# A change to a kernel

A Trainium2 kernel in raw Bass for eight cores. Each change is traced through the code before it is run; then its result is given, and at the end why.

## The inputs

From the reference program:

~~~python
kernel_name = 'mk_seq_preln_d1_jaxref_1024_773b11'
def setup_inputs(seed: int = 0):
    np.random.seed(seed)
    _w = jnp.asarray
    def _L0_attn_setup():
        import jax, jax.numpy as jnp
        import numpy as np
        key = jax.random.key(seed)
        ks = jax.random.split(key, 5)
        B, T, D = (4, 4096, 1024)
        x = jax.random.normal(ks[0], (B, T, D), dtype=jnp.float32)
        Wqkv = jax.random.normal(ks[1], (D, 3 * D), dtype=jnp.float32) * D ** (-0.5)
        bqkv = jax.random.normal(ks[2], (3 * D,), dtype=jnp.float32) * 0.02
        Wout = jax.random.normal(ks[3], (D, D), dtype=jnp.float32) * D ** (-0.5)
        bout = jax.random.normal(ks[4], (D,), dtype=jnp.float32) * 0.02
        return {'x': x, 'Wqkv': Wqkv, 'bqkv': bqkv, 'Wout': Wout, 'bout': bout}
    _L0_attn_in = _L0_attn_setup()
    def _L0_ffn_setup():
        import jax, jax.numpy as jnp
        import numpy as np
        LN_EPS = 1e-05
        def layer_norm(x, g, b):
            mu = jnp.mean(x, axis=-1, keepdims=True)
            var = jnp.mean(jnp.square(x - mu), axis=-1, keepdims=True)
            return (x - mu) * jax.lax.rsqrt(var + LN_EPS) * g + b
        def ternary_quant(w):
            scale = 1.0 / jnp.clip(jnp.mean(jnp.abs(w)), 1e-05)
            wq = jnp.clip(jnp.round(w * scale), -1.0, 1.0) / scale
            return w + jax.lax.stop_gradient(wq - w)
        key = jax.random.key(seed)
        ks = jax.random.split(key, 3)
        dim, hidden = (1024, 4096)
        B, S = (8, 1024)
        x = jax.random.normal(ks[0], (B, S, dim), dtype=jnp.float32)
        w1 = jax.random.normal(ks[1], (hidden, dim), dtype=jnp.float32) * 0.02
        w2 = jax.random.normal(ks[2], (dim, hidden), dtype=jnp.float32) * 0.02
        return {'x': x, 'ln1_g': jnp.ones((dim,), jnp.float32), 'ln1_b': jnp.zeros((dim,), jnp.float32), 'w1': w1, 'b1': jnp.zeros((hidden,), jnp.float32), 'ln2_g': jnp.ones((hidden,), jnp.float32), 'ln2_b': jnp.zeros((hidden,), jnp.float32), 'w2': w2, 'b2': jnp.zeros((dim,), jnp.float32)}
    _L0_ffn_in = _L0_ffn_setup()
    _d = {
        "L0_attn_x": _L0_attn_in["x"],
        "L0_attn_Wqkv": _L0_attn_in["Wqkv"],
        "L0_attn_bqkv": _L0_attn_in["bqkv"],
        "L0_attn_Wout": _L0_attn_in["Wout"],
        "L0_attn_bout": _L0_attn_in["bout"],
        "L0_ffn_ln1_g": _L0_ffn_in["ln1_g"],
        "L0_ffn_ln1_b": _L0_ffn_in["ln1_b"],
        "L0_ffn_w1": _L0_ffn_in["w1"],
        "L0_ffn_b1": _L0_ffn_in["b1"],
        "L0_ffn_ln2_g": _L0_ffn_in["ln2_g"],
        "L0_ffn_ln2_b": _L0_ffn_in["ln2_b"],
        "L0_ffn_w2": _L0_ffn_in["w2"],
        "L0_ffn_b2": _L0_ffn_in["b2"],
    }
    _x0 = _d["L0_attn_x"]
    _d["L0_attn_x"] = jax.random.normal(jax.random.fold_in(jax.random.key(seed), 1), (8, 4096, 1024), dtype=_x0.dtype)
    del _x0
    return _d
~~~

## The kernel

This version passes the check below. Parts that the changes do not touch are left out, as marked.

~~~python
import numpy as np
import ml_dtypes
from contextlib import ExitStack
import concourse.bass as bass
import concourse.mybir as mybir
from concourse.bass_utils import run_bass_kernel_spmd
F32 = mybir.dt.float32
BF16 = mybir.dt.bfloat16
FP8 = mybir.dt.float8e4
I8 = mybir.dt.int8
AF = mybir.ActivationFunctionType
ALU = mybir.AluOpType
AX = mybir.AxisListType
D = 1024
H = 4096
E3 = 3 * D
EPS = 1e-5
C_BQ = 0
C_G1 = 8
C_B1L = 16
C_B1F = 24
C_G2 = 56
C_B2L = 88
N_COLS = 120
NQ1 = 20
NK = 4
class Sem:
    def __init__(self, nc, es, name):
        self.h = es.enter_context(nc.semaphore(name))
        self.name = name
        self.n = 0
    def inc(self, inst, k=1):
        inst.then_inc(self.h, k)
        self.n += k
        return inst
def build_program(T):
    NT = T // 128
    NG = NT // 4
    nc = bass.Bass("TRN2", target_bir_lowering=False)
    x_d = nc.dram_tensor("x", [T, D], F32, kind="ExternalInput").ap()
    wqkv_d = nc.dram_tensor("wqkv", [D, E3], F32, kind="ExternalInput").ap()
    wout_d = nc.dram_tensor("wout", [D, D], F32, kind="ExternalInput").ap()
    w1t_d = nc.dram_tensor("w1t", [D, H], F32, kind="ExternalInput").ap()
    w2t_d = nc.dram_tensor("w2t", [H, D], F32, kind="ExternalInput").ap()
    cols_d = nc.dram_tensor("cols", [128, N_COLS], F32, kind="ExternalInput").ap()
    bkv_d = nc.dram_tensor("bkv", [1, 2 * D], F32, kind="ExternalInput").ap()
    bout_d = nc.dram_tensor("bout", [1, D], F32, kind="ExternalInput").ap()
    b2_d = nc.dram_tensor("b2", [1, D], F32, kind="ExternalInput").ap()
    out_d = nc.dram_tensor("out", [T, D], F32, kind="ExternalOutput").ap()
    x2_d = nc.dram_tensor("x2scr", [T, D], F32, kind="Internal").ap()
    zs_d = nc.dram_tensor("zscr", [4 * 128, 8 * 512], BF16, kind="Internal").ap()
# ... lines 52 to 57 left out
    def sb(name, shape, dtype):
        return es.enter_context(nc.sbuf_tensor(name, shape, dtype))
    with nc.sbuf_tensor("z1T", [128, 8 * T], BF16) as z1T:
# ... lines 61 to 70 left out
    cols = sb("cols_sb", [128, N_COLS], F32)
# ... lines 72 to 75 left out
    kvc = sb("kvc", [128, 16], F32)
# ... lines 77 to 81 left out
    def sbA(name, shape, dtype):
        return esA.enter_context(nc.sbuf_tensor(name, shape, dtype))
# ... lines 84 to 87 left out
    with nc.sbuf_tensor("kb4", [128, 4 * D], F32) as kb4:
# ... lines 89 to 93 left out
    with nc.sbuf_tensor("brow", [1, 2 * D], F32) as brow:
# ... lines 95 to 102 left out
    def sbB(name, shape, dtype):
        return esB.enter_context(nc.sbuf_tensor(name, shape, dtype))
    w1q = sbB("w1q", [128, 8 * H], FP8)
    w2q = sbB("w2q", [128, 32 * D], FP8)
    sbB("pad_wq", [128, 8 * D], BF16)
    wout = sbB("wout_sb", [128, 8 * D], BF16)
    sbB("pad_xr", [128, 4 * D], F32)
    wst2 = sbB("wst2", [128, 3 * 512], F32)
# ... lines 111 to 118 left out
    def sbC(name, shape, dtype):
        return esC.enter_context(nc.sbuf_tensor(name, shape, dtype))
# ... lines 121 to 136 left out
    tps = p1.enter_context(nc.psum_tensor("tps", [128, D], BF16))
    mis = p1.enter_context(nc.psum_tensor("mis", [128, 512], F32))
    kvps = [p1.enter_context(nc.psum_tensor(f"kvps{i}", [128, D], F32)) for i in range(3)]
    p1.close()
    p2 = ExitStack()
    q0ps = p2.enter_context(nc.psum_tensor("q0ps", [128, 512], F32))
    p2.enter_context(nc.psum_tensor("pad_mis2", [128, 512], F32))
    q1ps = p2.enter_context(nc.psum_tensor("q1ps", [128, 512], F32))
    zps = p2.enter_context(nc.psum_tensor("zps", [128, 1024], BF16))
    patt = [p2.enter_context(nc.psum_tensor(f"patt{i}", [128, D], F32)) for i in range(2)]
# ... lines 147 to 149 left out
    y1p0 = p3.enter_context(nc.psum_tensor("y1p0", [128, 512], F32))
    p3.enter_context(nc.psum_tensor("pad_mis3", [128, 512], F32))
    y1p1 = p3.enter_context(nc.psum_tensor("y1p1", [128, 512], F32))
    y2x = p3.enter_context(nc.psum_tensor("y2x", [128, 512], F32))
    y2p = [p3.enter_context(nc.psum_tensor(f"y2p{i}", [128, D], F32)) for i in range(2)]
    p3.close()
    y1p = [y1p0, y1p1]
    def S(name):
        return Sem(nc, es, name)
    xl = [S(f"xl{i}") for i in range(4)]
    wl = [S(f"wl{i}") for i in range(4)]
    w2l = [S(f"w2l{i}") for i in range(3)]
    x2s = [S(f"x2s{i}") for i in range(4)]
    x2l = [S(f"x2l{i}") for i in range(4)]
    ost = [S(f"ost{i}") for i in range(4)]
    kwl = [S(f"kwl{i}") for i in range(8)]
    vwl = [S(f"vwl{i}") for i in range(8)]
    wql = S("wql"); wol = [S(f"wol{i}") for i in range(2)]
    idl = S("idl"); coll = S("coll"); bkl = S("bkl"); bkm = S("bkm"); bkd = S("bkd"); boutl = S("boutl")
    b2l = S("b2l"); sell = S("sell")
    cini = S("cini"); gbd = S("gbd")
    bnd = S("bnd"); lsd = S("lsd"); h1d = S("h1d"); tpd = S("tpd"); hev = S("hev")
    kvm = S("kvm"); kve = S("kve"); knd = S("knd"); pd = S("pd"); acd = S("acd")
    wca = S("wca"); mrd = S("mrd"); mmm = S("mmm"); msc = S("msc"); q1d = S("q1d")
    kvf = S("kvf"); kvr = S("kvr")
    qmm = S("qmm"); qrd = S("qrd"); nad = S("nad"); qnm = S("qnm"); qns = S("qns")
    atm = S("atm"); xbd = S("xbd"); x2d = S("x2d"); rsd = S("rsd"); r2d = S("r2d"); z1d = S("z1d"); zpm = S("zpm")
    zev = S("zev"); q2d = S("q2d")
    y1d = S("y1d"); gld = S("gld"); sqd = S("sqd"); aqd = S("aqd"); h4d = S("h4d"); asd = S("asd")
    smm = S("smm"); vr2 = S("vr2"); sd2 = S("sd2"); y2d = S("y2d"); od = S("od")
    zst = [S(f"zst{i}") for i in range(4)]
    zld = [S(f"zld{i}") for i in range(4)]
    td = S("td"); ssd = S("ssd"); y2r = S("y2r")
    xb2 = S("xb2"); csm = S("csm"); rwd = S("rwd"); bcm = S("bcm"); cbd = S("cbd")
    wseq = [("m1", i) for i in range(32)] + [("m2", i) for i in range(18)]
    for i in range(14):
        wseq.append(("q1", i))
        wseq.append(("m2", 18 + i))
    wseq += [("q1", i) for i in range(14, NQ1)]
    NW = len(wseq)
# ... lines 190 to 197 left out
    STEP_M2 = wstep[m2_last] + 1
    assert wstep[q1_first] >= STEP_M1 + 3 and STEP_M2 + 1 < NT
    N1H = 2 * (32 - NQ1)
    NH = N1H + 2 * 32
    halves = [list(range(3 * t, min(3 * t + 3, NH))) for t in range(NT)]
    assert 3 * (NT - 2) >= NH
    def w1_src(i):
        c, qd = i // 4, i % 4
        return w1t_d[c * 128:(c + 1) * 128, qd * 1024:(qd + 1) * 1024]
    def w2_src(r):
        return w2t_d[r * 128:(r + 1) * 128, :]
    def w1_dst(i):
        c, qd = i // 4, i % 4
        return w1q[:, c * H + qd * 1024:c * H + (qd + 1) * 1024]
    def wslot(s):
        return wst[:, s * 1024:(s + 1) * 1024]
    def w2slot(h):
        return wst2[:, (h % 3) * 512:(h % 3 + 1) * 512]
    def half_src(h):
        if h < N1H:
            i, hh = NQ1 + h // 2, h % 2
            return w1_src(i)[:, hh * 512:(hh + 1) * 512]
        r, hh = (h - N1H) // 2, h % 2
        return w2_src(r)[:, hh * 512:(hh + 1) * 512]
    def half_dst(h):
        if h < N1H:
            i, hh = NQ1 + h // 2, h % 2
            return w1_dst(i)[:, hh * 512:(hh + 1) * 512]
        k = h - N1H
        return w2blk(k // 2, k % 2)
    def xslot(n):
        return xr[:, (n % 4) * D:(n % 4 + 1) * D]
    def x2slot(t):
        return x2r[:, (t % 4) * D:(t % 4 + 1) * D]
    def rows(dram, t):
        return dram[t * 128:(t + 1) * 128, :]
    def qblock(s, e, i):
        r, k = (e // 2, i) if s % 2 == 0 else (i, e // 2)
        o = r * 1024 + (e % 2) * 512 + k * 128
        return qT[:, o:o + 128]
    def qchunk(s, e):
        q4 = qT[:, :].rearrange("p (r k) -> p r k", r=4)
        if s % 2 == 0:
            return q4[:, e // 2, (e % 2) * 512:(e % 2 + 1) * 512]
        o = (e % 2) * 512 + (e // 2) * 128
        return q4[:, :, o:o + 128]
    def qpsum(s, e):
        if s == 0 and 2 <= e < 6:
            return patt[(e - 2) // 2][:, (e % 2) * 512:(e % 2 + 1) * 512]
        return qps[e % 2][:, :]
# ... lines 248 to 250 left out
    def kbuf(j):
        return kb4[:, j * D:(j + 1) * D] if j < NK else kb[:, :]
    def zslot(g):
        return g if g < 4 else 2 + g % 2
    def zgroup(slot):
        return z1T[:, slot * 4096:(slot + 1) * 4096]
    def ztile(n):
        zg = zgroup(n // 4).rearrange("p (c t) -> p c t", c=8)
        return zg[:, :, (n % 4) * 128:(n % 4 + 1) * 128]
    def zblock(n, c):
        o = (n // 4) * 4096 + c * 512 + (n % 4) * 128
        return z1T[:, o:o + 128]
    def zmoving(slot, c):
        return z1T[:, slot * 4096 + c * 512:slot * 4096 + (c + 1) * 512]
    def w2blk(r, hh):
        o = hh * 16384 + r * 512
        return w2q[:, o:o + 512]
    def hq(j, i):
        return h4T[:, :].rearrange("p (r t) -> p r t", r=32)[
            :, 16 * j:16 * j + 16, 256 * i:256 * i + 256]
    def s3d(st):
        return st[:, :].rearrange("p (r t) -> p r t", r=16)
    def left(p, r, u):
        o = u * 128
        if p in (1, 2):
            o += ((p - 1) * 16 + r) * 512
            return h4T[:, o:o + 128]
        if p in (4, 7):
            o += 256 + ((16 if p == 4 else 0) + r) * 512
            return h4T[:, o:o + 128]
        st = {3: s4t, 5: s1t, 6: s2t}[p]
        return st[:, r * 256 + o:r * 256 + o + 128]
    def right(p, r):
        if p == 1:
            return w2blk(r, 0)
        if p == 2:
            return w2blk(16 + r, 0)
        if p == 3:
            return w2blk(16 + r, 1)
        tw = {4: t4w, 5: t1w, 6: t2w, 7: t3w}[p]
        return tw[:, r * 512:(r + 1) * 512]
    def pbank(p, u):
        if p in (1, 6, 7):
            return y2p[0][:, u * 512:(u + 1) * 512]
        if p in (2, 5, 3):
            return y2p[1][:, u * 512:(u + 1) * 512]
        return y1p1[:, :] if u else y2x[:, :]
# ... lines 298 to 302 left out
    def y2_done(g):
        return 0 if g < 0 else 4 + 14 * g
    def rd_of(g, p, u):
        return 14 * (g - 1) + pseq.index((p, u)) + 1
    def out_order(g):
        return [4 * g + i for i in ((0, 1, 2, 3) if g == 0 else (2, 3, 0, 1))]
    stores = [t for g in range(NG) for t in out_order(g)]
    with es, nc.Block() as block:
        @block.sync
        def _(sy):
            def load_x(n):
                xl[n % 4].inc(sy.dma_start(out=xslot(n), in_=rows(x_d, n % NT)), 16)
            def store_z(g):
                sy.wait_ge(zev.h, 4 * g + 4)
                zst[g - 4].inc(sy.dma_start(out=zs_d[(g - 4) * 128:(g - 3) * 128, :],
                                            in_=zgroup(g)), 16)
# ... lines 319 to 329 left out
            for t in range(NT - 4):
                sy.wait_ge(x2s[t % 4].h, 16 * (t // 4 + 1))
                sy.wait_ge(z1d.h, t + 1)
                load_x(NT + t + 4)
                if t % 4 == 1 and 4 <= t // 4 - 1 < 7:
                    store_z(t // 4 - 1)
            for k in range(4):
# ... lines 337 to 345 left out
            for k, t in enumerate(stores):
# ... lines 347 to 351 left out
                g = k // 4
                if k % 4 == 3 and 1 <= g < 5:
                    sy.wait_ge(y1d.h, 32 * (g + 2))
                    sy.wait_ge(zst[g - 1].h, 16)
# ... lines 356 to 360 left out
        def _(gp):
# ... lines 362 to 368 left out
            def accumulate(u):
                gp.wait_ge(pd.h, u + 1)
                gp.wait_ge(acd.h, u + 1)
                acd.inc(gp.tensor_tensor(out=acc[:, :], in0=acc[:, :], in1=vb[:, :],
                                         op=ALU.add))
            for j in range(NT):
                if j >= 1:
# ... lines 376 to 380 left out
                if j == 20:
                    for c in range(6):
                        wol[0].inc(gp.dma_start(out=wout[:, c * D:(c + 1) * D],
                                                in_=wout_d[c * 128:(c + 1) * 128, :]), 16)
            accumulate(NT - 1)
            gp.wait_ge(acd.h, NT + 1)
            for c in range(6, 8):
                wol[1].inc(gp.dma_start(out=wout[:, c * D:(c + 1) * D],
                                        in_=wout_d[c * 128:(c + 1) * 128, :]), 16)
            def xb(t):
                n = NT + t
                if t == 0:
                    gp.wait_ge(boutl.h, 16)
                gp.wait_ge(xl[n % 4].h, 16 * (n // 4 + 1))
                xbd.inc(gp.tensor_tensor(out=xslot(n), in0=xslot(n), in1=boutb[:, :],
                                         op=ALU.add))
            def norm_add(s, e):
                gp.wait_ge(qrd.h, 8 * s + e + 1)
                b = sq[:, (e % 2) * 512:(e % 2 + 1) * 512]
                if e == 0:
                    if s >= 1:
                        gp.wait_ge(qnm.h, s)
                    nad.inc(gp.tensor_copy(out=nacc[:, :], in_=b))
                else:
                    gp.wait_ge(nad.h, 8 * s + e)
                    nad.inc(gp.tensor_tensor(out=nacc[:, :], in0=nacc[:, :], in1=b,
                                             op=ALU.add))
            for e in range(7):
                norm_add(0, e)
            xb(0)
            norm_add(0, 7)
            for t in range(NT):
                s, i = t // 4, t % 4
                if t + 1 < NT:
                    xb(t + 1)
                if s + 1 < NG:
                    norm_add(s + 1, 2 * i)
                    norm_add(s + 1, 2 * i + 1)
            for g in range(NG):
                for m in range(32):
                    k = 32 * g + m
                    gp.wait_ge(sqd.h, k + 1)
                    a = accq[:, (g % 2) * 512:(g % 2 + 1) * 512]
                    b = sqb[:, (m % 2) * 512:(m % 2 + 1) * 512]
                    if m == 0:
                        if g >= 2:
                            gp.wait_ge(smm.h, g - 1)
                        aqd.inc(gp.tensor_copy(out=a, in_=b))
                    else:
                        gp.wait_ge(aqd.h, k)
                        aqd.inc(gp.tensor_tensor(out=a, in0=a, in1=b, op=ALU.add))
                if g == 0:
                    gp.wait_ge(cbd.h, 2)
                for t in range(4) if g == 0 else ():
                    gp.wait_ge(x2l[t % 4].h, 16 * (t // 4 + 1))
                    xb2.inc(gp.tensor_tensor(out=x2slot(t), in0=x2slot(t),
                                             in1=beta2b[:, :], op=ALU.add))
        @block.scalar
        def _(sc):
            idl.inc(sc.dma_start(out=identb[:, :], in_=ident_d.ap()), 16)
            bkl.inc(sc.dma_start(out=brow[:, :], in_=bkv_d), 16)
            coll.inc(sc.dma_start(out=cols[:, :], in_=cols_d), 16)
            def ln_std(n, tile_scale, tile_bias):
                st = stA[:, (n % 4) * 16:(n % 4 + 1) * 16]
                sc.wait_ge(bnd.h, n + 1)
                lsd.inc(sc.activation(out=st[:, 14:15], in_=st[:, 13:14], func=AF.Sqrt,
                                      scale=tile_scale, bias=tile_bias))
            def load_w(i):
                kind, ch = wseq[i]
                src = w2_src(ch) if kind == "m2" else w1_src(ch)
                wl[i % 4].inc(sc.dma_start(out=wslot(i % 4), in_=src), 16)
            def consume(i):
                kind, ch = wseq[i]
                sc.wait_ge(wl[i % 4].h, 16 * (i // 4 + 1))
                if kind == "q1":
# ... lines 456 to 459 left out
                    wca.inc(sc.activation(out=r8[:, (ch % 2) * 1024:(ch % 2 + 1) * 1024],
                                          in_=wslot(i % 4), func=AF.Identity,
                                          scale=mc[:, 1:2], bias=cst[:, 2:3]))
                else:
                    col = ch if kind == "m1" else 32 + ch
                    wca.inc(sc.activation(out=wslot(i % 4), in_=wslot(i % 4), func=AF.Abs,
                                          accum_out=wpart[:, col:col + 1]))
                if i >= 1 and i + 3 < NW:
                    sc.wait_ge(wca.h, i)
                    load_w(i + 3)
            def h1_norm(n):
                st = stA[:, (n % 4) * 16:(n % 4 + 1) * 16]
                sc.wait_ge(rsd.h, n + 1)
                if n >= 2:
                    sc.wait_ge(tpd.h, n - 1)
                h1d.inc(sc.activation(out=h1[:, (n % 2) * D:(n % 2 + 1) * D], in_=xslot(n),
                                      func=AF.Identity, scale=st[:, 15:16],
                                      bias=st[:, 13:14]))
            def k_norm(j):
                ks = kst[:, (j % 4) * 3:(j % 4 + 1) * 3]
                sc.wait_ge(kve.h, kv_pos[j, 0] + 1)
                sc.activation(out=jk[:, :], in_=kbuf(j), func=AF.Square,
                              accum_out=ks[:, 0:1])
                sc.drain()
                knd.inc(sc.activation(out=ks[:, 1:2], in_=ks[:, 0:1], func=AF.Sqrt))
            sc.wait_ge(cini.h, 1)
            for n in range(2):
# ... lines 487 to 489 left out
            for v in range(2):
                bkd.inc(sc.activation(out=bkvb[:, v * D:(v + 1) * D], in_=kvps[v + 1][:, :],
                                      func=AF.Identity, bias=cst[:, 2:3]))
            ln_std(2, 1.0, cst[:, 0:1])
            h1_norm(2)
# ... lines 495 to 509 left out
            def load_w2(h):
                w2l[h % 3].inc(sc.dma_start(out=w2slot(h), in_=half_src(h)), 16)
            def round2(h):
                sc.wait_ge(w2l[h % 3].h, 16 * (h // 3 + 1))
                if h == N1H:
                    sc.wait_ge(msc.h, 2)
                if h >= 2:
                    sc.wait_ge(q2d.h, h - 1)
                k = 1 if h < N1H else 3
                r2d.inc(sc.activation(out=r82[:, (h % 2) * 512:(h % 2 + 1) * 512],
                                      in_=w2slot(h), func=AF.Identity,
                                      scale=mc[:, k:k + 1], bias=cst[:, 2:3]))
                if h >= 1 and h + 2 < NH:
                    sc.wait_ge(r2d.h, h)
                    load_w2(h + 2)
            def q_chunk(s, e):
                sc.wait_ge(qmm.h, 8 * s + e + 1)
                ps = qpsum(s, e)
                src = ps
                if s == 0 and e == 0:
                    sc.wait_ge(kvr.h, 1)
                    sc.wait_ge(tpd.h, NT)
                if s >= 1:
                    sc.wait_ge(atm.h, 4 * (s - 1) + e // 2 + 1)
                if s % 2 == 1:
                    src = ps.rearrange("p (r k) -> p r k", r=4)
                sc.activation(out=qchunk(s, e), in_=src, func=AF.Identity,
                              scale=kvc[:, e:e + 1], bias=kvc[:, 8 + e:9 + e])
                if s >= 1 or e >= 2:
                    sc.wait_ge(nad.h, 8 * s + e - 1)
                qrd.inc(sc.activation(out=sq[:, (e % 2) * 512:(e % 2 + 1) * 512],
                                      in_=ps, func=AF.Square,
                                      bias=cols[:, C_BQ + e:C_BQ + e + 1]))
            def z1_norm(t):
                st = stA[:, (t % 4) * 16:(t % 4 + 1) * 16]
                sc.wait_ge(rsd.h, NT + t + 1)
                if t == 0:
                    sc.wait_ge(knd.h, NT)
                if t >= 2:
                    sc.wait_ge(zpm.h, t - 1)
                z1d.inc(sc.activation(out=z1[:, (t % 2) * D:(t % 2 + 1) * D],
                                      in_=xslot(NT + t), func=AF.Identity,
                                      scale=st[:, 15:16], bias=st[:, 13:14]))
            def store_x2(t):
                x2s[t % 4].inc(sc.dma_start(out=rows(x2_d, t), in_=xslot(NT + t)), 16)
# ... lines 555 to 559 left out
            for e in range(7):
                q_chunk(0, e)
            for t in range(NT):
                s, i = t // 4, t % 4
                if t == 0:
                    q_chunk(0, 7)
                elif (t - 1) // 4 + 1 < NG:
                    q_chunk((t - 1) // 4 + 1, 2 * ((t - 1) % 4) + 1)
                if t >= 1:
                    ln_std(NT + t - 1, 1.0 + EPS, cst[:, 1:2])
                    store_x2(t - 1)
                for h in halves[t][:1]:
                    round2(h)
                if t >= 1:
                    z1_norm(t - 1)
                if i == 0:
                    sc.wait_ge(qnm.h, s + 1)
                    qns.inc(sc.activation(out=qst[:, (s % 2) * 8:(s % 2) * 8 + 4],
                                          in_=mis[:, 16:20], func=AF.Sqrt))
                for h in halves[t][1:2]:
                    round2(h)
                if s + 1 < NG:
                    q_chunk(s + 1, 2 * i)
                for h in halves[t][2:]:
                    round2(h)
            ln_std(2 * NT - 1, 1.0 + EPS, cst[:, 1:2])
            store_x2(NT - 1)
            z1_norm(NT - 1)
            def square(k):
                m = k % 32
                sc.wait_ge(gld.h, k + 1)
                if k >= 2:
                    sc.wait_ge(aqd.h, k - 1)
                sqd.inc(sc.activation(out=sqb[:, (m % 2) * 512:(m % 2 + 1) * 512],
                                      in_=h4r[:, (m % 4) * 512:(m % 4 + 1) * 512],
                                      func=AF.Square))
            sc.wait_ge(atm.h, NT)
            sc.wait_ge(msc.h, 1)
            for g in range(NG):
                for m in range(32):
# ... lines 600 to 603 left out
                    gld.inc(sc.activation(out=h4r[:, (m % 4) * 512:(m % 4 + 1) * 512],
                                          in_=y1p[m % 2][:, :], func=AF.Gelu,
                                          scale=mc[:, 0:1],
                                          bias=cols[:, C_B1F + m:C_B1F + m + 1]))
                    if m >= 1:
                        square(k - 1)
                square(32 * g + 31)
                sv = sB[:, (g % 2) * 32:(g % 2 + 1) * 32]
                sc.wait_ge(vr2.h, g + 1)
                sd2.inc(sc.activation(out=sv[:, 16:20], in_=sv[:, 12:16], func=AF.Sqrt))
                if g + 1 < NG:
                    sc.drain()
                    sc.activation(out=kst[:, 0:1], in_=cst[:, 2:3], func=AF.Gelu,
                                  bias=cst[:, 2:3])
        @block.tensor
        def _(te):
            def transposes(j):
                te.wait_ge(h1d.h, j + 1)
                if j >= 1:
                    te.wait_ge(hev.h, j)
                hs = h1[:, (j % 2) * D:(j % 2 + 1) * D]
                for c in range(8):
                    mm = te.transpose(out=tps[:, c * 128:(c + 1) * 128],
                                      in_=hs[:, c * 128:(c + 1) * 128],
                                      identity=identb[:, :])
                tpd.inc(mm)
            def kv_mm(j, v):
                idx = kv_pos[j, v]
# ... lines 632 to 635 left out
                if idx >= 3:
                    te.wait_ge(kve.h, idx - 2)
                wls = vwl if v else kwl
                ps = kvps[idx % 3]
                for c in range(8):
                    if j == 0:
                        te.wait_ge(wls[c].h, 16)
                    for hh in range(2):
                        w0 = c * 2 * D + v * D + hh * 512
                        mm = te.matmul(out=ps[:, hh * 512:(hh + 1) * 512],
                                       lhsT=zblock(j, c),
                                       rhs=wkv[:, w0:w0 + 512],
# ... lines 648 to 670 left out
                    te.wait_ge(mrd.h, 2)
                    mmm.inc(te.matmul(out=mis[:, 1:2], lhsT=onesf[:, :], rhs=mc[:, 9:10],
                                      start=True, stop=True))
                if j >= NK:
                    kv_mm(j, 1)
            def q_mm(s, e):
                k = 8 * s + e
                if k == 0:
                    te.wait_ge(wql.h, 16 * 8)
                if k == 1:
                    te.wait_ge(kve.h, 2 * NT)
                if k >= 8:
                    te.wait_ge(qrd.h, k - 1)
                elif k >= 6:
                    te.wait_ge(qrd.h, k - 5)
                for c in range(8):
                    mm = te.matmul(out=qpsum(s, e),
                                   lhsT=wq[:, c * D + e * 128:c * D + (e + 1) * 128],
                                   rhs=zmoving(s, c),
                                   start=(c == 0), stop=(c == 7))
                qmm.inc(mm)
            def column_sums(r0, r1):
                for r in range(r0, r1):
                    te.wait_ge(q2d.h, N1H + 2 * r + 2)
                    if r == 0:
                        te.wait_ge(gbd.h, 1)
                        te.wait_ge(qrd.h, 8 * NG)
                    for hh in range(2):
                        mm = te.matmul(out=qps[hh][0:4, :],
                                       lhsT=gb4[:, r * 4:(r + 1) * 4],
                                       rhs=w2blk(r, hh),
                                       start=(r == 0), stop=(r == 31))
                if r1 == 32:
                    csm.inc(mm)
            def z_transposes(t):
                te.wait_ge(z1d.h, t + 1)
                if t >= 1:
                    te.wait_ge(zev.h, t)
                zs = z1[:, (t % 2) * D:(t % 2 + 1) * D]
                for c in range(8):
                    mm = te.transpose(out=zps[:, c * 128:(c + 1) * 128],
                                      in_=zs[:, c * 128:(c + 1) * 128],
                                      identity=identb[:, :])
                zpm.inc(mm)
            def query_norms(s):
                te.wait_ge(nad.h, 8 * s + 8)
                for k in range(4):
                    mm = te.matmul(out=mis[:, 16 + k:17 + k],
                                   lhsT=nacc[:, k * 128:(k + 1) * 128],
                                   rhs=onesf[:, 0:1], start=True, stop=True)
                qnm.inc(mm)
            def attn(s, i):
                t = 4 * s + i
                if t == 0:
                    te.wait_ge(wol[0].h, 16 * 6)
                if t >= 2:
                    te.wait_ge(x2d.h, t - 1)
                if t == 0:
                    te.wait_ge(qrd.h, 6)
                for c in range(8):
                    if i == 0:
                        te.wait_ge(qrd.h, 8 * s + c + 1)
                    if t == 0 and c == 6:
                        te.wait_ge(wol[1].h, 16 * 2)
                    if i == 0 and c == 7:
                        query_norms(s)
                    for hh in range(2):
                        mm = te.matmul(out=patt[t % 2][:, hh * 512:(hh + 1) * 512],
                                       lhsT=qblock(s, c, i),
                                       rhs=wout[:, c * D + hh * 512:c * D + (hh + 1) * 512],
                                       start=(c == 0), stop=(c == 7))
                atm.inc(mm)
            for e in range(6):
                q_mm(0, e)
            te.wait_ge(acd.h, NT + 1)
            te.wait_ge(msc.h, 2)
            for e in range(8):
                mm = te.matmul(out=mis[:, 8 + e:9 + e], lhsT=acc[:, e * 128:(e + 1) * 128],
                               rhs=onesf[:, 0:1], start=True, stop=True)
            kvf.inc(mm)
            q_mm(0, 6)
            q_mm(0, 7)
            for t in range(NT):
                s, i = t // 4, t % 4
                if t == NT - 1:
                    column_sums(24, 32)
                attn(s, i)
                if s + 1 < NG:
                    q_mm(s + 1, 2 * i)
                    q_mm(s + 1, 2 * i + 1)
                elif t < NT - 1:
                    column_sums(8 * i, 8 * i + 8)
                if t >= 1:
                    z_transposes(t - 1)
            def y1_mm(g, m):
                k = 32 * g + m
                if m == 0:
                    te.wait_ge(zev.h, 4 * g + 4)
                    if g >= 4:
                        te.wait_ge(zld[g - 4].h, 16)
                if k == 0:
                    te.wait_ge(q1d.h, NQ1)
                    te.wait_ge(q2d.h, N1H)
                    te.wait_ge(rwd.h, 2)
                if k >= 2:
                    te.wait_ge(gld.h, k - 1)
# ... lines 777 to 782 left out
            def product(g, p, u):
                if p == 1:
                    if g == 1:
                        te.wait_ge(od.h, 4)
                    else:
                        te.wait_ge(y2r.h, rd_of(g - 1, 7, u))
                    te.wait_ge(h4d.h, 32 * g + 16)
                elif p == 2:
                    if g >= 2:
                        te.wait_ge(y2r.h, rd_of(g - 1, 3, u))
                    te.wait_ge(h4d.h, 32 * g + 32)
                elif p in (6, 7, 5, 3):
                    before = {6: 1, 7: 6, 5: 2, 3: 5}[p]
                    te.wait_ge(ssd.h, 4 * (g - 1) + {5: 1, 6: 2, 7: 3, 3: 4}[p])
                    te.wait_ge(y2r.h, rd_of(g, before, u))
                if g == 1 and p in (4, 6, 5, 7):
                    te.wait_ge(td.h, {5: 1, 7: 2, 6: 3, 4: 4}[p])
                for r in range(16):
                    mm = te.matmul(out=pbank(p, u), lhsT=left(p, r, u), rhs=right(p, r),
                                   start=(r == 0 and p in (1, 2, 4, 5)),
                                   stop=(r == 15), skip_group_check=True)
                y2d.inc(mm)
            def statistics(g):
                te.wait_ge(aqd.h, 32 * g + 32)
                te.wait_ge(asd.h, 32 * g + 32)
                for i in range(4):
                    te.matmul(out=mis[:, 24 + i:25 + i],
                              lhsT=accs[:, (g % 2) * 512 + i * 128:(g % 2) * 512 + (i + 1) * 128],
                              rhs=onesf[:, 0:1], start=True, stop=True)
                    mm = te.matmul(out=mis[:, 28 + i:29 + i],
                                   lhsT=accq[:, (g % 2) * 512 + i * 128:(g % 2) * 512 + (i + 1) * 128],
                                   rhs=onesf[:, 0:1], start=True, stop=True)
                smm.inc(mm)
            def y2_mm(g, i):
                t = 4 * g + i
                if t >= 2:
                    te.wait_ge(od.h, t - 1)
                else:
                    te.wait_ge(cbd.h, 2)
                for m in range(32):
# ... lines 823 to 830 left out
            for g in range(NG):
                for m in range(32):
                    y1_mm(g, m)
                    if g == 0 and m == 2:
                        z_transposes(NT - 1)
                    if g == 0 and m == 8:
                        te.wait_ge(x2d.h, NT)
                        te.wait_ge(sell.h, 16)
# ... lines 839 to 856 left out
        def _(dv):
# ... lines 858 to 862 left out
            def stats(n):
                st = stA[:, (n % 4) * 16:(n % 4 + 1) * 16]
                xs = xslot(n)
                dv.bn_stats(out=st[:, 0:6], in_=xs[:, 0:512])
                dv.bn_stats(out=st[:, 6:12], in_=xs[:, 512:1024])
                dv.drain()
                bnd.inc(dv.bn_aggr(out=st[:, 12:14], in_=st[:, 0:12]))
            def rstd(n):
                st = stA[:, (n % 4) * 16:(n % 4 + 1) * 16]
                dv.wait_ge(lsd.h, n + 1)
                dv.reciprocal(out=st[:, 15:16], in_=st[:, 14:15])
                dv.drain()
                rsd.inc(dv.scalar_tensor_tensor(out=st[:, 13:14], in0=st[:, 12:13],
                                                scalar=-1.0, in1=st[:, 15:16],
                                                op0=ALU.mult, op1=ALU.mult))
            def stats_a1(n):
                dv.wait_ge(xl[n % 4].h, 16 * (n // 4 + 1))
                stats(n)
            def clip1(q):
                dv.wait_ge(wca.h, q1_load[q] + 1)
                q1d.inc(dv.tensor_scalar(out=w1_dst(q),
                                         in0=r8[:, (q % 2) * 1024:(q % 2 + 1) * 1024],
                                         scalar1=1.0, scalar2=-1.0, op0=ALU.min,
                                         op1=ALU.max, saturate=False))
            def evac_t(n):
                dv.wait_ge(tpd.h, n + 1)
                hev.inc(dv.tensor_copy(out=ztile(n),
                                       in_=tps[:, :].rearrange("p (c t) -> p c t", c=8)))
            def evac_k(j):
                idx = kv_pos[j, 0]
                dv.wait_ge(kvm.h, idx + 1)
                if j > NK:
                    dv.wait_ge(knd.h, j)
                    dv.wait_ge(pd.h, j)
                kve.inc(dv.tensor_tensor(out=kbuf(j), in0=kvps[idx % 3][:, :],
                                         in1=bkvb[:, 0:D], op=ALU.add))
            def evac_v(j):
                idx = kv_pos[j, 1]
                dv.wait_ge(kvm.h, idx + 1)
                if j >= 1:
                    dv.wait_ge(acd.h, j + 1)
                kve.inc(dv.tensor_tensor(out=vb[:, :], in0=kvps[idx % 3][:, :],
                                         in1=bkvb[:, D:2 * D], op=ALU.add))
            def product(j):
                ks = kst[:, (j % 4) * 3:(j % 4 + 1) * 3]
                dv.wait_ge(knd.h, j + 1)
                dv.reciprocal(out=ks[:, 2:3], in_=ks[:, 1:2])
                dv.drain()
                pd.inc(dv.scalar_tensor_tensor(out=vb[:, :], in0=kbuf(j),
                                               scalar=ks[:, 2:3], in1=vb[:, :],
                                               op0=ALU.mult, op1=ALU.mult))
            def means(j):
                for w, at, last in ((0, STEP_M1, m1_last), (1, STEP_M2, m2_last)):
                    if j == at:
                        dv.wait_ge(wca.h, last + 1)
                        mrd.inc(dv.reduce_sum(out=mc[:, 8 + w:9 + w],
                                              in_=wpart[:, 32 * w:32 * w + 32], axis=AX.X))
                    if j == at + 2 or (j == NT and at + 2 == NT):
                        dv.wait_ge(mmm.h, w + 1)
                        dv.tensor_scalar(out=mc[:, 2 * w:2 * w + 1], in0=mis[:, w:w + 1],
                                         scalar1=1.0 / (H * D), scalar2=EPS,
                                         op0=ALU.mult, op1=ALU.max)
                        dv.drain()
                        msc.inc(dv.reciprocal(out=mc[:, 2 * w + 1:2 * w + 2],
                                              in_=mc[:, 2 * w:2 * w + 1]))
                        dv.drain()
            for n in range(3):
                stats_a1(n)
# ... lines 931 to 934 left out
            for j in range(NT):
                for u in range(NK) if j == NK else range(j - 1, j) if j > NK else ():
                    evac_v(u)
                    product(u)
# ... lines 939 to 943 left out
                if j + 2 < NT:
                    evac_t(j + 2)
                for i in (of_step[j - 1] if j >= 1 else []):
                    if wseq[i][0] == "q1":
                        clip1(wseq[i][1])
                means(j)
                if j == 4:
                    dv.wait_ge(coll.h, 16)
                    g3 = gb4[:, :].rearrange("p (r k) -> p r k", k=4)
                    for k0, c0 in ((0, C_G2), (2, C_B2L)):
                        src = cols[:, c0:c0 + 32]
                        dv.tensor_copy(out=g3[:, :, k0], in_=src)
                        dv.drain()
                        last = dv.tensor_tensor(out=g3[:, :, k0 + 1], in0=src,
                                                in1=g3[:, :, k0], op=ALU.subtract)
                    gbd.inc(last)
# ... lines 960 to 964 left out
            means(NT)
            def clip2(h):
                dv.wait_ge(r2d.h, h + 1)
                if h == N1H:
                    dv.wait_ge(kvm.h, 2 * NT)
                q2d.inc(dv.tensor_scalar(out=half_dst(h),
                                         in0=r82[:, (h % 2) * 512:(h % 2 + 1) * 512],
                                         scalar1=1.0, scalar2=-1.0, op0=ALU.min,
                                         op1=ALU.max, saturate=False))
            def z_evac(t):
                dv.wait_ge(zpm.h, t + 1)
                for c in range(8):
                    last = dv.tensor_scalar(
                        out=zblock(t, c),
                        in0=zps[:, c * 128:(c + 1) * 128],
                        scalar1=cols[:, C_G1 + c:C_G1 + c + 1],
                        scalar2=cols[:, C_B1L + c:C_B1L + c + 1],
                        op0=ALU.mult, op1=ALU.add)
                zev.inc(last)
            def residual(s, i):
                t = 4 * s + i
                dv.wait_ge(atm.h, t + 1)
                dv.wait_ge(xbd.h, t + 1)
                x2d.inc(dv.scalar_tensor_tensor(
                    out=xslot(NT + t), in0=patt[t % 2][:, :],
                    scalar=qst[:, (s % 2) * 8 + 4 + i:(s % 2) * 8 + 5 + i],
                    in1=xslot(NT + t), op0=ALU.mult, op1=ALU.add))
                dv.drain()
            dv.wait_ge(kvf.h, 1)
            dv.tensor_copy(out=kvc[:, 0:8], in_=mis[:, 8:16])
            dv.drain()
            kvr.inc(dv.tensor_tensor(out=kvc[:, 8:16], in0=kvc[:, 0:8],
                                     in1=cols[:, C_BQ:C_BQ + 8], op=ALU.mult))
            for t in range(NT):
                s, i = t // 4, t % 4
                if i == 0:
                    dv.wait_ge(qns.h, s + 1)
                    dv.reciprocal(out=qst[:, (s % 2) * 8 + 4:(s % 2) * 8 + 8],
                                  in_=qst[:, (s % 2) * 8:(s % 2) * 8 + 4])
                    dv.drain()
                if t == NT - 1:
                    dv.wait_ge(csm.h, 1)
                    for hh in range(2):
                        rwd.inc(dv.tensor_copy(out=rowsb[0:4, hh * 512:(hh + 1) * 512],
                                               in_=qps[hh][0:4, :]))
                residual(s, i)
                for h in halves[t][:2]:
                    clip2(h)
                stats(NT + t)
                if t >= 1:
                    z_evac(t - 1)
                rstd(NT + t)
                for h in halves[t][2:]:
                    clip2(h)
            def h4_chunk(g, m):
                k = 32 * g + m
                a = accs[:, (g % 2) * 512:(g % 2 + 1) * 512]
                hr = h4r[:, (m % 4) * 512:(m % 4 + 1) * 512]
                dv.wait_ge(gld.h, k + 1)
                if m == 0 and g >= 1:
                    dv.wait_ge(y2d.h, y2_done(g - 1))
                h4d.inc(dv.tensor_scalar(out=h4T[:, m * 512:(m + 1) * 512], in0=hr,
                                         scalar1=cols[:, C_G2 + m:C_G2 + m + 1],
                                         scalar2=None, op0=ALU.mult))
                if m == 0:
                    if g >= 2:
                        dv.wait_ge(smm.h, g - 1)
                    asd.inc(dv.tensor_copy(out=a, in_=hr))
                else:
                    dv.wait_ge(asd.h, k)
                    asd.inc(dv.tensor_tensor(out=a, in0=a, in1=hr, op=ALU.add))
            def tail(g, i):
                t = 4 * g + i
                sv = sB[:, (g % 2) * 32:(g % 2 + 1) * 32]
                xs = x2slot(t)
                dv.wait_ge(xb2.h, t + 1)
                dv.scalar_tensor_tensor(out=xs, in0=cs2b[:, :], scalar=sv[:, 28 + i:29 + i],
                                        in1=xs, op0=ALU.mult, op1=ALU.add)
                dv.wait_ge(y2d.h, t + 1)
                dv.drain()
                od.inc(dv.scalar_tensor_tensor(out=xs, in0=y2p[t % 2][:, :],
                                               scalar=sv[:, 24 + i:25 + i], in1=xs,
                                               op0=ALU.mult, op1=ALU.add))
            def weight_sum(out, in0, in1):
                for q in range(4):
                    f = slice(q * 2048, (q + 1) * 2048)
                    last = dv.tensor_tensor(out=out[:, f], in0=in0[:, f], in1=in1[:, f], saturate=False,
                                            op=ALU.subtract)
                td.inc(last)
                dv.drain()
            def moments(g):
                sv = sB[:, (g % 2) * 32:(g % 2 + 1) * 32]
                dv.wait_ge(smm.h, g + 1)
                dv.tensor_scalar(out=sv[:, 0:4], in0=mis[:, 24:28], scalar1=1.0 / H,
                                 scalar2=None, op0=ALU.mult)
                dv.tensor_scalar(out=sv[:, 4:8], in0=mis[:, 28:32], scalar1=1.0 / H,
                                 scalar2=EPS, op0=ALU.mult, op1=ALU.add)
                dv.drain()
                dv.tensor_tensor(out=sv[:, 8:12], in0=sv[:, 0:4], in1=sv[:, 0:4],
                                 op=ALU.mult)
                dv.drain()
                vr2.inc(dv.tensor_tensor(out=sv[:, 12:16], in0=sv[:, 4:8], in1=sv[:, 8:12],
                                         op=ALU.subtract))
            def factors(g):
                sv = sB[:, (g % 2) * 32:(g % 2 + 1) * 32]
                dv.wait_ge(sd2.h, g + 1)
                dv.reciprocal(out=sv[:, 20:24], in_=sv[:, 16:20])
                dv.drain()
                dv.tensor_scalar(out=sv[:, 24:28], in0=sv[:, 20:24], scalar1=mc[:, 2:3],
                                 scalar2=None, op0=ALU.mult)
                dv.scalar_tensor_tensor(out=sv[:, 28:32], in0=sv[:, 0:4], scalar=-1.0,
                                        in1=sv[:, 20:24], op0=ALU.mult, op1=ALU.mult)
                dv.drain()
            def constants(g, i):
                t = 4 * g + i
                xs = x2slot(t)
                dv.scalar_tensor_tensor(out=xs, in0=cs2b[:, :],
                                        scalar=sB[:, (g % 2) * 32 + 28 + i:(g % 2) * 32 + 29 + i],
                                        in1=xs, op0=ALU.mult, op1=ALU.add)
                dv.drain()
                dv.tensor_tensor(out=xs, in0=xs, in1=beta2b[:, :], op=ALU.add)
                dv.drain()
            def add_product(g, p, u):
                dv.wait_ge(y2d.h, y2_done(g - 1) + pseq.index((p, u)) + 1)
# ... lines 1089 to 1156 left out
    def f32(name):
        return np.asarray(inputs[name], dtype=np.float32)
    def col(v):
        return v.reshape(-1, 128).T
    bqkv = f32("L0_attn_bqkv")
    x = f32("L0_attn_x")
    cols = np.concatenate(
        [col(bqkv[0:D]), col(f32("L0_ffn_ln1_g")), col(f32("L0_ffn_ln1_b")),
         col(f32("L0_ffn_b1")), col(f32("L0_ffn_ln2_g")), col(f32("L0_ffn_ln2_b"))], axis=1)
# ... lines 1166 to 1181 left out
def kernel(**inputs):
    per_core = _shard_inputs(inputs)
    T = per_core[0]["x"].shape[0]
    nc = build_program(T)
    res = run_bass_kernel_spmd(nc, per_core, core_ids=list(range(len(per_core))))
    return np.stack([r["out"] for r in res.results], axis=0)
~~~

## The check

Each version is built for the chip and then run in the instruction-level simulator with its race detector on. The run must end, and the outputs must be finite and agree with the reference within bounds. A version can fail by a data race, a semaphore race, a deadlock, NaN or inf, wrong values, a read of memory that it has not written, or a refusal by the build. The simulator fills memory that was never written with NaN and refuses most reads of bytes that still belong to an earlier tile. The race detector takes semaphore waits and drains, with what follows from them, as order. Queue order serves between TensorE's matmuls and transposes, except in the row-tile case below; on another engine it does not order a compute instruction's write after an earlier compute instruction's read, whatever the distance. It also counts as data races, when nothing orders them, two engines on one PSUM bank and 32-partition quadrant, reads included; two matmuls from different row tiles of one tiling mode into one bank and quadrant; and two Pool instructions in which different Q7 cores both read or both write the same 16 partitions, the cores being counted from each operand's start partition. A wait on an engine's compute instruction covers its earlier compute instructions. Most reads of SBUF or PSUM bytes last written under another tensor's name are refused, padding included.

## Change 1, to the kernel above

~~~diff
--- before.py
+++ after.py
@@ -171,7 +171,7 @@
     bnd = S("bnd"); lsd = S("lsd"); h1d = S("h1d"); tpd = S("tpd"); hev = S("hev")
     kvm = S("kvm"); kve = S("kve"); knd = S("knd"); pd = S("pd"); acd = S("acd")
     wca = S("wca"); mrd = S("mrd"); mmm = S("mmm"); msc = S("msc"); q1d = S("q1d")
-    kvf = S("kvf"); kvr = S("kvr")
+    kvf = S("kvf"); q0e = S("q0e"); wsd = S("wsd")
     qmm = S("qmm"); qrd = S("qrd"); nad = S("nad"); qnm = S("qnm"); qns = S("qns")
     atm = S("atm"); xbd = S("xbd"); x2d = S("x2d"); rsd = S("rsd"); r2d = S("r2d"); z1d = S("z1d"); zpm = S("zpm")
     zev = S("zev"); q2d = S("q2d")
@@ -405,10 +405,11 @@
                     gp.wait_ge(nad.h, 8 * s + e)
                     nad.inc(gp.tensor_tensor(out=nacc[:, :], in0=nacc[:, :], in1=b,
                                              op=ALU.add))
-            for e in range(7):
+            for e in range(4):
                 norm_add(0, e)
             xb(0)
-            norm_add(0, 7)
+            for e in range(4, 8):
+                norm_add(0, e)
             for t in range(NT):
                 s, i = t // 4, t % 4
                 if t + 1 < NT:
@@ -526,15 +527,12 @@
                 sc.wait_ge(qmm.h, 8 * s + e + 1)
                 ps = qpsum(s, e)
                 src = ps
-                if s == 0 and e == 0:
-                    sc.wait_ge(kvr.h, 1)
-                    sc.wait_ge(tpd.h, NT)
+                if s % 2 == 1:
+                    src = ps.rearrange("p (r k) -> p r k", r=4)
                 if s >= 1:
                     sc.wait_ge(atm.h, 4 * (s - 1) + e // 2 + 1)
-                if s % 2 == 1:
-                    src = ps.rearrange("p (r k) -> p r k", r=4)
-                sc.activation(out=qchunk(s, e), in_=src, func=AF.Identity,
-                              scale=kvc[:, e:e + 1], bias=kvc[:, 8 + e:9 + e])
+                    sc.activation(out=qchunk(s, e), in_=src, func=AF.Identity,
+                                  bias=cols[:, C_BQ + e:C_BQ + e + 1])
                 if s >= 1 or e >= 2:
                     sc.wait_ge(nad.h, 8 * s + e - 1)
                 qrd.inc(sc.activation(out=sq[:, (e % 2) * 512:(e % 2 + 1) * 512],
@@ -572,12 +570,12 @@
                     round2(h)
                 if t >= 1:
                     z1_norm(t - 1)
+                for h in halves[t][1:2]:
+                    round2(h)
                 if i == 0:
                     sc.wait_ge(qnm.h, s + 1)
                     qns.inc(sc.activation(out=qst[:, (s % 2) * 8:(s % 2) * 8 + 4],
                                           in_=mis[:, 16:20], func=AF.Sqrt))
-                for h in halves[t][1:2]:
-                    round2(h)
                 if s + 1 < NG:
                     q_chunk(s + 1, 2 * i)
                 for h in halves[t][2:]:
@@ -683,6 +681,7 @@
                     te.wait_ge(qrd.h, k - 1)
                 elif k >= 6:
                     te.wait_ge(qrd.h, k - 5)
+                    te.wait_ge(q0e.h, k - 5)
                 for c in range(8):
                     mm = te.matmul(out=qpsum(s, e),
                                    lhsT=wq[:, c * D + e * 128:c * D + (e + 1) * 128],
@@ -721,19 +720,17 @@
                 qnm.inc(mm)
             def attn(s, i):
                 t = 4 * s + i
-                if t == 0:
-                    te.wait_ge(wol[0].h, 16 * 6)
                 if t >= 2:
                     te.wait_ge(x2d.h, t - 1)
                 if t == 0:
                     te.wait_ge(qrd.h, 6)
+                    te.wait_ge(q0e.h, 6)
                 for c in range(8):
-                    if i == 0:
+                    if t == 0:
+                        te.wait_ge(wsd.h, c + 1)
+                        te.wait_ge(q0e.h, c + 1)
+                    elif i == 0:
                         te.wait_ge(qrd.h, 8 * s + c + 1)
-                    if t == 0 and c == 6:
-                        te.wait_ge(wol[1].h, 16 * 2)
-                    if i == 0 and c == 7:
-                        query_norms(s)
                     for hh in range(2):
                         mm = te.matmul(out=patt[t % 2][:, hh * 512:(hh + 1) * 512],
                                        lhsT=qblock(s, c, i),
@@ -757,7 +754,13 @@
                 attn(s, i)
                 if s + 1 < NG:
                     q_mm(s + 1, 2 * i)
+                    if i == 0:
+                        query_norms(s)
                     q_mm(s + 1, 2 * i + 1)
+                elif i == 0:
+                    column_sums(0, 4)
+                    query_norms(s)
+                    column_sums(4, 8)
                 elif t < NT - 1:
                     column_sums(8 * i, 8 * i + 8)
                 if t >= 1:
@@ -990,14 +993,38 @@
                     scalar=qst[:, (s % 2) * 8 + 4 + i:(s % 2) * 8 + 5 + i],
                     in1=xslot(NT + t), op0=ALU.mult, op1=ALU.add))
                 dv.drain()
+            def q0_evac(e):
+                dv.wait_ge(qmm.h, e + 1)
+                q0e.inc(dv.tensor_scalar(out=qchunk(0, e), in0=qpsum(0, e),
+                                         scalar1=cols[:, C_BQ + e:C_BQ + e + 1],
+                                         scalar2=None, op0=ALU.add))
+            def scale_wout(c):
+                if c == 0:
+                    dv.wait_ge(wol[0].h, 16 * 6)
+                if c == 6:
+                    dv.wait_ge(wol[1].h, 16 * 2)
+                w = wout[:, c * D:(c + 1) * D]
+                wsd.inc(dv.tensor_scalar(out=w, in0=w, scalar1=kvc[:, c:c + 1],
+                                         scalar2=None, op0=ALU.mult))
+            dv.drain()
+            dv.wait_ge(tpd.h, NT)
+            for e in range(5):
+                q0_evac(e)
             dv.wait_ge(kvf.h, 1)
             dv.tensor_copy(out=kvc[:, 0:8], in_=mis[:, 8:16])
+            q0_evac(5)
             dv.drain()
-            kvr.inc(dv.tensor_tensor(out=kvc[:, 8:16], in0=kvc[:, 0:8],
-                                     in1=cols[:, C_BQ:C_BQ + 8], op=ALU.mult))
+            for c in range(4):
+                scale_wout(c)
+            q0_evac(6)
+            for c in range(4, 8):
+                scale_wout(c)
+            q0_evac(7)
             for t in range(NT):
                 s, i = t // 4, t % 4
                 if i == 0:
+                    for h in halves[t][:2]:
+                        clip2(h)
                     dv.wait_ge(qns.h, s + 1)
                     dv.reciprocal(out=qst[:, (s % 2) * 8 + 4:(s % 2) * 8 + 8],
                                   in_=qst[:, (s % 2) * 8:(s % 2) * 8 + 4])
@@ -1008,8 +1035,9 @@
                         rwd.inc(dv.tensor_copy(out=rowsb[0:4, hh * 512:(hh + 1) * 512],
                                                in_=qps[hh][0:4, :]))
                 residual(s, i)
-                for h in halves[t][:2]:
-                    clip2(h)
+                if i > 0:
+                    for h in halves[t][:2]:
+                        clip2(h)
                 stats(NT + t)
                 if t >= 1:
                     z_evac(t - 1)
~~~

### Trace

1. The hunks, in order.
 - Semaphores: `kvr` is removed; `q0e` and `wsd` are added.
 - Pool: `norm_add(0, 4..6)` moves after `xb(0)`.
 - ACT `q_chunk`: the waits on `kvr` and `tpd` go. For s = 0 the Identity evacuation into qT goes, and only the Square into `sq` remains. For s >= 1 the Identity takes plain bias `cols[:, C_BQ + e]`.
 - ACT main loop: `round2` of the second half moves before the `qnm` wait.
 - TensorE `q_mm`: k = 6, 7 also wait on `q0e`.
 - TensorE `attn`: the `wol` waits go; t = 0 waits on `wsd` and `q0e`. `query_norms` moves out to after `q_mm(s + 1, 0)`, or between column sums.
 - DVE: `q0_evac` (qT from the q PSUM banks), `scale_wout` (wout in place) and reordered `clip2`.

2. Names and arithmetic. `kvr` had one increment and one wait, and both are removed. Previously q was scaled by kv with bias kv*bq. Now `scale_wout(c)` multiplies `wout[:, c*D:(c+1)*D]`, whose partition p is input feature c*128+p, by `kvc[p, c]`. The product q*kv*Wout is the same contraction. For s >= 1 the bias is bq alone, matching `q0_evac`. `kvc[:, 8:16]` has no printed reader left. The values agree, apart from rounding at a different operand.

3. Does `scale_wout` read loaded, ordered bytes? c = 0 waits `wol[0]` at 96 = 6*16, which covers chunks 0 to 5, and c = 6 waits `wol[1]` at 32, which covers 6 and 7. `kvc` is copied after `kvf`, and `dv.drain()` stands before the first scaling. TensorE's `attn(0, 0)` waits `wsd` c+1 before chunk c, and later tiles follow on the same queue. This closes.

4. Could the reordered waits deadlock at the start? `q_mm(0, 0..5)` needs no `q0e`. DVE `q0_evac(0..4)` needs `qmm` 1 to 5, which come without `kvf`. TensorE then issues `kvf` after `acd` and `msc`; DVE copies kvc and evacuates e = 5. `q_mm(0, 6)` needs `qrd` 1 and `q0e` 1, and `q_mm(0, 7)` needs 2 of each; both are met early. `q0_evac(6)` needs `qmm` 7, `q0_evac(7)` needs `qmm` 8. On Pool, `xb(0)` now precedes `norm_add(0, 4)`; it needs only the x load and the bias row. ACT at e = 7 waits `nad` 6, given by `norm_add(0, 5)`. No cycle shows here.

5. Does the moved `query_norms` starve anything? At t = 0, `q_mm(1, 0)` has k = 8 and waits `qrd` 7; then `query_norms(0)` waits `nad` 8, which needs Square(0, 7), placed at the start of ACT's t = 0. ACT does `round2(0)` and `round2(1)`, which have no `q2d` wait, then takes `qnm` 1. DVE does `clip2(0)` and `clip2(1)` before `qns`, so both are ready. At t = 4, `round2(12)` waits `q2d` 11 and `round2(13)` waits 12; both counts come from clips of t <= 3. At t = NT-4, `column_sums(0, 4)` waits at most `q2d` 24 + 8 = 32, reached by half 31 at t = 10. This closes.

6. Bank `mis`: DVE reads columns 8 to 15 and TensorE later writes columns 16 to 19. `attn(0, 0)` waits `wsd` 1, whose increment follows the copy and the drain, before `query_norms(0)`. For the next s, `nad` 8(s+1)+8 rests on a Square that ACT issues after the Sqrt read of s, and a wait on an engine's compute instruction covers its earlier compute instructions. This closes too.

7. Are the new q writes and the remaining Square ordered against old users of their memory? For h1 readers, DVE has `dv.wait_ge(tpd.h, NT)`, and ACT's `qmm` 1 covers TensorE's earlier transposes. The allocations of qT and sq are in omitted lines, so aliasing with other phase-one buffers cannot be judged from what is printed.

8. The q PSUM banks at s = 0 now have two readers. `q0_evac(0)` is `dv.wait_ge(qmm.h, e + 1)` and then a VectorE read of `in0=qpsum(0, e)`, i.e. `qps[0]`, one full 2 KiB bank on 128 partitions. `q_chunk(0, 0)` is `sc.wait_ge(qmm.h, 8 * s + e + 1)` and then the Square with `in_=ps`, the same bank and all four quadrants. Formerly both reads were ACT instructions. Does anything order DVE against ACT now?

9. Possible orders, tested. ACT has no wait on `q0e`; its only waiters are TensorE's `q_mm` and `attn`. DVE's evacuation does not wait on `qrd`. ACT's `nad` wait leads through Pool back to `qrd`, not to DVE. For e = 0 both need only `qmm` 1, and the `tpd` wait on DVE is already implied by that matmul. The same holds at e = 2 (`patt[0]`, first bank): `nad` 1 on one side, `qmm` 3 on both. At e = 5, `kvf` gates only DVE and is not derived from Square(0, 5); TensorE's wait for `qrd` comes only at `q_mm(0, 6)`. At e = 7, DVE's preceding wol waits do not depend on Square(0, 7). No path of waits or drains joins the pair in either direction.

10. Do two reads matter? The Trainium skill's PSUM page says ScalarE reading with VectorE reading one bank and quadrant raises `PSUM_COLLISION`, and asks for semaphores by bank and quadrant. The check counts reads too. The pair at e = 0 is therefore a race, whatever the timing of the two instructions.

11. Overwrite hazards after that: `q_mm(0, 6)` and `q_mm(0, 7)` wait on both readers, and `attn(0, 0)` waits `qrd` 6 and `q0e` 6 before patt is reused. `q_mm(1, 0)` rewrites `qps[0]` after `attn(0, 0)` has waited `q0e` 8. These close the writes, not the double read.

12. Weighing: arithmetic, loads and start-up progress hold. The first fault is the unordered DVE and ACT read of `qps[0]` at e = 0, repeated for the other seven chunks. It rests on printed waits alone, and no schedule supplies an order. The forecast is a data race by PSUM bank conflict.

Verdict before the run: it fails with a data race (chance of passing: 4 in 100).

### Result

The version failed with a data race.

~~~text
PsumBankConflict: PSUM bank conflict (core 0): Activation READ(q0ps) and the earlier DVE READ(q0ps) both use PSUM bank 0, partitions 0-31, and nothing orders them: the earlier instruction is DVE instruction #355 and engine Activation is only synchronized with DVE instructions through #352.
Prior Instruction I-13007 : DVE TensorScalarPtr out=[dt.bfloat16@qT_set:[[4096, 128], [1, 512]]] in=[dt.float32@q0ps_set:[[512, 128], [1, 512]], dt.float32@cols_sb_set:[[120, 128], [1, 1]]] op0=AluOpType.add reverse0=False op1=AluOpType.bypass reverse1=False apply_transpose=False is_tensor_scalar_addr=False is_scalar_tensor_tensor=False is_tensor_tensor_scan=False negate_second_output=False  update:S[q0e]++1
Current Instruction I-2179 : ACT Activation out=[dt.float32@sq_set:[[1024, 128], [1, 512]]] in=[dt.float32@q0ps_set:[[512, 128], [1, 512]], dt.float32@cols_sb_set:[[120, 128], [1, 1]], 1, 0] func=ActivationFunctionType.Square  update:S[qrd]++1
~~~

## Trying a fix

Steps 8 to 10 found this fault: DVE #355, which increments `q0e`, is `q0_evac(0)`, and the ACT Square incrementing `qrd` is `q_chunk(0, 0)`. Both read `q0ps`, bank 0, while ACT knows DVE only through #352. One ACT wait on `q0e` orders all eight pairs.

~~~diff
--- before.py
+++ after.py
@@ -534,4 +534,6 @@
                     sc.activation(out=qchunk(s, e), in_=src, func=AF.Identity,
                                   bias=cols[:, C_BQ + e:C_BQ + e + 1])
+                if s == 0:
+                    sc.wait_ge(q0e.h, e + 1)
                 if s >= 1 or e >= 2:
                     sc.wait_ge(nad.h, 8 * s + e - 1)
~~~

Each s = 0 Square now follows the evacuation of its own chunk, so no bank has two unordered readers. `q0_evac(5)` needs `kvf`, which needs no later Square; `q_mm(0, 6)` and `q_mm(0, 7)` need only counts 1 and 2, so no cycle forms. Chunk 7 waits for the wout scalings, whose loads Pool issues earlier. The main risk is a reused buffer, such as `sq` or `nacc`, that the removed `kvr` wait protected, since their allocations are left out. Chance of passing: 80 in 100.

The patched version passed the check.

The pass confirms that the added wait orders the two readers at each of the eight chunks and that the start-up does not deadlock; the patched version was not run on a chip. It cures the fault and keeps the change. It gives up the freedom of the Square to run before its evacuation: Square 5 now follows `kvf`, and Squares 6 and 7 follow wout scalings as well. The pass shows no fault from the removed `kvr` wait.

## Why change 1 failed

The deciding rule is in the check's text and on the Trainium skill's PSUM page, which measured `PSUM_COLLISION` and wrong data for a ScalarE read with a VectorE read on one bank and quadrant. Before the change both readers were ACT instructions, so the two reads came from one engine and could not form such a pair. A chip could raise that error and return wrong data whenever the two reads overlap in time; this kernel was not run on a chip.

The trace in hindsight. The forecast was right, by the real cause. Steps 8 to 10 decided it and hold.

The failing run settles nothing beyond the pair. The patched version keeps the rescaled wout, the moved `query_norms` and the clip order, so its pass supports steps 2 to 6 in the simulator. Step 7 left aliasing of qT and sq open, resting on left-out lines; the pass shows no such fault in the patched version. No second fault was named.

To carry over. When a change moves one of two reads of a PSUM bank to another engine, look for a path of waits that leads from one reader to the other, directly or through a third engine: sharing the producer's semaphore does not order the two, and ScalarE and VectorE reads of one bank and quadrant collide when they overlap in time.
